# A change to a kernel

A Trainium2 kernel in raw Bass. Each change is traced through the code before it is run; then its result is given, and at the end why.

## The inputs

From the reference program:

~~~python
kernel_name = 'mk_gnn_resnorm_d1_gnn_r8_35aaa1'
_drawn_inputs = setup_inputs
def setup_inputs(seed: int=0):
    np.random.seed(seed)
    _w = jnp.asarray
    def _rec_inputs():
        import jax
        import jax.numpy as jnp
        _gk = jax.random.key(seed)
        x = -0.0005121 + 1.001 * jax.random.normal(jax.random.fold_in(_gk, 1), (6250, 64), jnp.float32)
        src = jax.random.randint(jax.random.fold_in(_gk, 2), (200000,), 0, 6250, jnp.int32)
        dst = jax.random.randint(jax.random.fold_in(_gk, 3), (200000,), 0, 6250, jnp.int32)
        _o = jnp.argsort(dst, stable=True)
        src = src[_o]
        dst = dst[_o]
        edge_attr_64 = -9.77346e-05 + 0.999888 * jax.random.normal(jax.random.fold_in(_gk, 12), (200000, 64), jnp.float32)
        return (x, src, dst, edge_attr_64)
    x, src, dst, edge_attr_64 = _rec_inputs()
    def _L0_gnn_setup():
        import jax, jax.numpy as jnp
        import numpy as np
        N_NODES = 6250
        N_EDGES = 100000
        D_EDGE = 64
        D_NODE = 64
        D_IN = 2 * D_EDGE + D_NODE
        D_HID = 256
        D_OUT = 64
        key = jax.random.key(seed)
        ks = jax.random.split(key, 6)
        node_feat = jax.random.normal(ks[0], (N_NODES, D_NODE), dtype=jnp.float32)
        edge_feat = jax.random.normal(ks[1], (N_EDGES, D_EDGE), dtype=jnp.float32)
        senders = jax.random.randint(ks[2], (N_EDGES,), 0, N_NODES, dtype=jnp.int32)
        receivers = jax.random.randint(ks[3], (N_EDGES,), 0, N_NODES, dtype=jnp.int32)
        W1 = jax.random.normal(ks[4], (D_IN, D_HID), dtype=jnp.float32) * (1.0 / np.sqrt(D_IN))
        b1 = jnp.zeros((D_HID,), dtype=jnp.float32)
        W2 = jax.random.normal(ks[5], (D_HID, D_OUT), dtype=jnp.float32) * (1.0 / np.sqrt(D_HID))
        b2 = jnp.zeros((D_OUT,), dtype=jnp.float32)
        return {'node_feat': node_feat, 'edge_feat': edge_feat, 'senders': senders, 'receivers': receivers, 'W1': W1, 'b1': b1, 'W2': W2, 'b2': b2}
    _L0_gnn_all = _L0_gnn_setup()
    _L0_gnn_in = {k: v for k, v in _L0_gnn_all.items() if k in ('W1', 'b1', 'W2', 'b2')}
    del _L0_gnn_all
    return {'x': x, 'src': src, 'dst': dst, 'edge_attr_64': edge_attr_64, 'L0_gnn_W1': _L0_gnn_in['W1'], 'L0_gnn_b1': _L0_gnn_in['b1'], 'L0_gnn_W2': _L0_gnn_in['W2'], 'L0_gnn_b2': _L0_gnn_in['b2']}
def setup_inputs(seed=0):
    import zlib
    import numpy as np
    out = dict(_drawn_inputs(seed))
    spreads = {'L0_gnn_b1': (0.0, 0.355), 'L0_gnn_b2': (0.0, 0.281)}
    factors = {}
    for name, (base, spread) in spreads.items():
        noise = np.random.default_rng([zlib.crc32(name.encode()), seed]).standard_normal(out[name].shape)
        drawn = base * np.exp(spread * noise) if base else spread * noise
        out[name] = jnp.asarray(drawn.astype(out[name].dtype))
    for name, factor in factors.items():
        out[name] = (out[name] * factor).astype(out[name].dtype)
    return out
~~~

## The kernel

This version passes the check below. Parts that the changes do not touch are left out, as marked.

~~~python
from contextlib import ExitStack
import concourse.bass as bass
from concourse import mybir
from concourse.alu_op_type import AluOpType as ALU
N_NODES = 6250
N_EDGES = 200000
D = 64
D_HID = 256
P = 128
EPS = 1e-05
COLS = 16
QUAD = 4
# ... lines 13 to 23 left out
assert N_CHUNKS % 2 == 0 and LAST_EDGES % HALF == 0 and PAD <= LAST_EDGES and 0 < LAST_PARTS < P
# ... lines 25 to 28 left out
assert TABLE_ROWS >= N_NODES + P and TABLE_ROWS % P == 0
# ... lines 30 to 33 left out
assert NT % (2 * GT) == 0
FIRST = 2
MINIS = 3
MINI = 4
SHARE = MINIS * MINI
SHARE_FROM = COLS - SHARE
SLOTS = P // 2
GROUP_NODES = 448
SLOT_GROUPS = -(-N_NODES // GROUP_NODES)
NODE_PAIRS = SLOT_GROUPS // 2
PAIR_NODES = 2 * GROUP_NODES
SLOT_COLS = SLOT_GROUPS * SLOTS
# ... lines 46 to 48 left out
SHARE_CHUNKS = N_CHUNKS - FIRST - SUMS
SHARE_PAIRS = SHARE_CHUNKS // 2
TILES = SHARE_CHUNKS * MINIS
# ... lines 52 to 59 left out
for u in range(SUMS + 1):
    lo, hi = max(a for a in SUM_AT if a <= u), min(a for a in SUM_AT if a >= u)
    SUM_FROM.append(SUM_AT[lo] + (SUM_AT[hi] - SUM_AT[lo]) * (u - lo) // max(1, hi - lo) // 2 * 2)
assert len(GROUP_ENDS) == NODE_PAIRS - 1 and SUM_FROM == sorted(SUM_FROM)
# ... lines 64 to 75 left out
BATCHES_OF_RANKS = 2
BATCH_CHUNKS = SHARE_CHUNKS // BATCHES_OF_RANKS
BATCH_TILES = BATCH_CHUNKS * MINIS
RANKS = SLOT_GROUPS * BATCH_TILES
assert SLOT_GROUPS % 2 == 0 and PAIR_NODES == SLOT_COLS and SHARE_CHUNKS % BATCHES_OF_RANKS == 0
assert FIRST % 2 == 0 and SHARE_CHUNKS % 2 == 0 and TILES % ROUND == 0 and OH_BUFS % ROUND == 0 and TILES % 2 == 0 and RANKS <= 4 * 512
assert NODE_PAIRS % 2 == 1 and SLOT_GROUPS * GROUP_NODES <= TABLE_ROWS
assert SHARE_FROM == QUAD == OUT_TABLES and COLS % OUT_TABLES == 0
CODE = 0x3000
POW = 60
def build(nc, x, src, dst, edges, w1, b1, w2, b2, consts, out):
# ... lines 87 to 92 left out
    fp16 = mybir.dt.float16
# ... lines 94 to 96 left out
    with ExitStack() as ctx:
        def sb(name, shape, dt=fp32):
            return ctx.enter_context(nc.sbuf_tensor(name, shape, dt))
        def ps(name, shape):
            return ctx.enter_context(nc.psum_tensor(name, shape, fp32))
        def sem(name):
            return ctx.enter_context(nc.semaphore(name))
        cst = sb("cst", [P, 3 * P + 4 + SLOT_COLS + NODE_PAIRS + SLOT_GROUPS])
        ident = cst[:, 0:P]
# ... lines 106 to 112 left out
        group_slot = cst[:, 3 * P + 3 + SLOT_COLS + NODE_PAIRS:3 * P + 3 + SLOT_COLS + NODE_PAIRS + SLOT_GROUPS]
        minus_limit = cst[:, 3 * P + 3 + SLOT_COLS + NODE_PAIRS + SLOT_GROUPS:]
        iota_h = sb("iota_h", [P, SLOT_COLS], fp16)
        iota_rows = sb("iota_rows", [P, HOT // HOT_ROW, HOT_ROW + 2], fp16)
        above_bf = sb("above_bf", [P, P], bf16)
        nothing = sb("nothing", [P, 6 * D], bf16)
        ones_bf = sb("ones_bf", [P, P], bf16)
        slot = sb("slot", [P, SHARE_CHUNKS + 1, SHARE])
        share_nodes = sb("share_nodes", [P, SHARE_CHUNKS + 1, SHARE, 2], bf16)
        fullest = sb("fullest", [P, 1])
        over = sb("over", [P, 2])
# ... lines 124 to 129 stand in the diff
        cols_code = [sb(f"cols_code{n}", [P, N_CHUNKS, COLS], i16) for n in range(2)]
        cols_f = [sb(f"cols_f{n}", [P, N_CHUNKS, COLS]) for n in range(2)]
        lowest = sb("lowest", [N_CHUNKS, HALVES])
        highest = sb("highest", [N_CHUNKS, HALVES])
        wide = sb("wide", [N_CHUNKS, HALVES])
        diag = sb("diag", [N_CHUNKS, HALVES, N_CHUNKS])
        base = sb("base", [P, HALVES, N_CHUNKS])
        rel = sb("rel", [P, N_CHUNKS, COLS], bf16)
        win_at = sb("win_at", [1, 1 + N_CHUNKS, HALVES], i32)
# ... lines 139 to 164 left out
        with ExitStack() as early:
# ... lines 166 to 168 left out
            share_f = sb_early("share_f", [P, MINI, TILES])
            node_i = sb_early("node_i", [P, MINI, TILES], i32)
            slot_row = sb_early("slot_row", [1, SLOT_GROUPS, BATCH_TILES], bf16)
            from_group = sb_early("from_group", [P, MINI, SLOT_GROUPS + 1, BATCH_TILES], bf16)
            in_group = sb_early("in_group", [P, MINI, SLOT_GROUPS, BATCH_TILES], bf16)
            before = sb_early("before", [P, MINI, SLOT_GROUPS, BATCH_TILES], bf16)
            counts = sb_early("counts", [P, SLOT_GROUPS, BATCH_TILES], bf16)
            with ExitStack() as first:
                rows_i = [first.enter_context(nc.sbuf_tensor("rows_i0", [N_CHUNKS, CHUNK], i32)), rows_i1]
                rows_f = [first.enter_context(nc.sbuf_tensor(f"rows_f{n}", [N_CHUNKS, CHUNK], fp32)) for n in range(2)]
# ... lines 179 to 187 stand in the diff
                return middle.enter_context(nc.sbuf_tensor(name, shape, dt))
            with ExitStack() as sharing:
                to_slot = [sharing.enter_context(nc.sbuf_tensor(f"to_slot{m}", [P, MINI, SLOT_COLS], bf16)) for m in range(MINIS)]
                slots_out = [sharing.enter_context(nc.sbuf_tensor(f"slots_out{b}", [P, NODE_PAIRS, MINIS, SLOT_W], bf16))
                             for b in range(2)]
            to_node = sb_middle("to_node", [P, OH_BUFS, HOT], bf16)
            apart = sb_middle("apart", [P, APARTS, HOT], bf16)
            slot_rel = [sb_middle(f"slot_rel{r}", [P, PART_TILES]) for r in range(RING)]
            halves_sum = [sb_middle(f"halves_sum{k}", [P, HOT]) for k in range(4)]
            used = (OH_BUFS + APARTS) * HOT // 2 + RING * PART_TILES + 4 * HOT
            sb_middle("end_sharing", [P, MINIS * MINI * SLOT_COLS // 2 + NODE_PAIRS * MINIS * SLOT_W - used])
# ... lines 199 to 208 left out
        sb("room", [P, CHUNK + 2 * MINI * TILES + (3 * MINI * RANKS + MINI * BATCH_TILES + 2 * RANKS) // 2
                    + max(3 * CHUNK, (MINI + 1) * RANKS // 2)])
        psum = ps("psum", [P, 8, 512])
        bank = [psum[:, n, :] for n in range(8)]
        ps_nodes = bank[0]
        ps_pay = bank[1]
        ps_win = [[bank[2 + b][D * h:D * (h + 1), 0:WINDOW] for h in range(HALVES)] for b in range(2)]
        ps_share = bank[4:8]
        ps_y = bank[2:4]
        ps_back = [bank[2 + b][:, 2 * P:4 * P] for b in range(2)]
        ps_hid = [bank[4 + 2 * b:6 + 2 * b] for b in range(2)]
        ps_fold = [bank[n][D:2 * D, 0:HOT] for n in (3, 2)]
        all_ranks = psum[:, 4:8, :].rearrange("p a k -> p (a k)")[:, 0:RANKS]
        s_cst = sem("s_cst")
        s_row = [sem(f"s_row{n}") for n in range(2)]
        s_w = sem("s_w")
        s_x = sem("s_x")
# ... lines 226 to 234 stand in the diff
        s_pad = sem("s_pad")
        s_pre = sem("s_pre")
        s_tp = sem("s_tp")
        s_te = sem("s_te")
        s_b = sem("s_b")
        s_f = [sem(f"s_f{n}") for n in range(2)]
        s_codes = sem("s_codes")
        s_rows_code = [sem(f"s_rows_code{n}") for n in range(2)]
        s_rows_rest = sem("s_rows_rest")
        s_over = sem("s_over")
# ... lines 245 to 291 left out
        s_o = sem("s_o")
        s_y = sem("s_y")
        s_half = sem("s_half")
        s_yT = sem("s_yT")
        s_yTs = sem("s_yTs")
        s_st = sem("s_st")
        s_ag = sem("s_ag")
        s_mv = sem("s_mv")
        s_rs = sem("s_rs")
        s_ln = sem("s_ln")
# ... lines 302 to 311 stand in the diff
            def __init__(self, n, cols=COLS, window=False, share=False, sums=False, only=0):
                self.n, self.cols, self.window, self.share, self.sums, self.only = n, cols, window, share, sums, only
                self.quads = [(QUAD * q, min(QUAD, cols - QUAD * q)) for q in range(-(-cols // QUAD))]
        EARLY = Mode(0, window=True)
        SHARING = Mode(0, SHARE_FROM, window=True, share=True)
        SUMMING = Mode(0, window=True, sums=True)
        BY_DST = Mode(1)
        SHARE_BY_SRC = Mode(0, only=SHARE_FROM)
        END_SHARE = FIRST + SHARE_CHUNKS
        SCATTERED = 16 * ((SHARE_FROM * SHARE_CHUNKS + COLS * (N_CHUNKS - SHARE_CHUNKS)) // OUT_TABLES + 1)
        assert END_SHARE % 2 == 0
# ... lines 323 to 334 left out
        def early_chunks(chunk):
            for b in range(FIRST):
                chunk(b, 0, b, EARLY, None)
        def sharing_loop(e, chunk, apart=0, between=None):
            def pair(i):
                for b in range(2):
                    chunk(2 * i + b + FIRST, i + FIRST // 2, b, SHARING, 2 * i + b)
            with e.Fori(0, SHARE_PAIRS - apart) as i:
                pair(i)
            for i in range(apart):
                between(i)
                pair(SHARE_PAIRS - apart + i)
        def is_final(c):
            return isinstance(c, int) and c == N_CHUNKS - 1
        def summing_loop(e, chunk):
            for u in range(SUMS):
                c = END_SHARE + u
                chunk(c, c // 2, c % 2, SUMMING, u)
# ... lines 353 to 359 left out
        CHUNK_ROUNDS = MINIS * ROUNDS
        BANKS = len(ps_share)
        assert CHUNK_ROUNDS == MINIS * QUADS and ROUNDS % BANKS == 0
# ... lines 363 to 395 left out
        def _(e):
# ... lines 397 to 418 left out
            def step(c, i, b, mode, at):
                if not (isinstance(c, int) and c + 2 >= N_CHUNKS):
                    e.wait_ge(s_rest, c + 3)
                    load_chunk(c + 2, b)
                if mode.share:
                    e.wait_ge(s_slot_ev, CHUNK_ROUNDS * (at + 1) + BANKS)
                    e.dma_start(slot_tab[:, :, bass.ds(at * (MINIS * SLOT_W), MINIS * SLOT_W)].rearrange("g p w -> p g w"),
                                slots_out[b][:, :, :, :].rearrange("p g m w -> p g (m w)")).then_inc(s_slot_out[b], 16)
                if mode is SUMMING:
                    for k in range(RING, PARTS * NODE_PAIRS):
                        if SUM_FROM[at] < first_tile(k - RING + 1) <= SUM_FROM[at + 1]:
                            e.wait_ge(s_tile, first_tile(k - RING + 1) + OH_BUFS)
                            load_part(k // PARTS, k % PARTS)
            for b in range(2):
                load_chunk(b, b)
            early_chunks(step)
# ... lines 435 to 443 left out
            def first_pieces(i):
                assert PART_FROM[RING] <= MINIS * 2 * (SHARE_PAIRS // 2)
# ... lines 446 to 454 left out
            sharing_loop(e, step, apart=RING * PIECES // 2, between=first_pieces)
# ... lines 456 to 461 left out
            summing_loop(e, step)
# ... lines 463 to 473 left out
            e.wait_ge(s_pre, PRE_FLAG)
# ... lines 475 to 503 left out
        def _(e):
# ... lines 505 to 514 left out
            def add_chunk(c, i, b, mode, at):
                e.wait_ge(s_tgt, c + 1)
                for t in range(mode.cols):
# ... lines 518 to 520 left out
                    if mode.window:
# ... lines 522 to 525 left out
                        e.indirect_dma_start(out_tab, at, payload[b][:, t, :], None,
                                             element_offset=k * TABLE_ROWS * D, compute_op=ALU.add).then_inc(s_tab[k], 16)
                    else:
                        e.wait_ge(s_in, 16 * (COLS * (c - N_CHUNKS) + t + 1))
                        e.nop(nofuse=True)
                        e.indirect_dma_start(in_tab if mode is BY_DST else out_tab, at, payload[b][:, t, :], None,
                                             compute_op=ALU.add).then_inc(s_in, 16)
# ... lines 533 to 538 left out
            sharing_loop(e, add_chunk)
# ... lines 540 to 543 left out
            e.wait_ge(s_pre, PRE_FLAG)
# ... lines 545 to 566 left out
        def _(e):
            e.dma_start(cst[:, :], consts).then_inc(s_cst, 16)
            e.wait_ge(s_pre, 1)
            e.sem_inc(s_ev, 2)
            def code_rows(n, q):
                code, own = quad_rows(n, q)
                e.activation(code, own, ACT.Copy, bias=float(CODE)).then_inc(s_rows_code[n], 1)
            for n in range(2):
                e.wait_ge(s_row[n], 64)
                e.activation(rows_f[n][:, :], rows_i[n][:, :], ACT.Copy).then_inc(s_f[n], 1)
                if n == 0:
                    code_rows(0, 0)
            for w, (n, a, z) in enumerate(TBATCH):
                e.wait_ge(s_tp, w + 1)
                e.activation(cols_f[n][:, :, a:z].rearrange("p c j -> p j c"),
                             bank[w % 4][:, 0:(z - a) * N_CHUNKS].rearrange("p (j c) -> p j c", c=N_CHUNKS),
                             ACT.Copy).then_inc(s_te, 1)
            def split_hi(i, c, b):
                e.wait_ge(s_feat[b], 32 * (i + 1))
                e.wait_ge(s_quad, QUADS * c + 1)
                e.activation(parts[b][:, :, 1:1 + D], feat[b][:, :, :], ACT.Copy).then_inc(s_hi, 1)
            def put_nodes(s, b):
                e.activation(parts[b][:, SHARE_FROM:COLS, 1 + 3 * D:1 + SLOT_W],
                             share_nodes[:, bass.ds(s, 1), :, :].rearrange("p a k w -> p (a k) w"),
                             ACT.Copy).then_inc(s_nodes_in, 1)
            def split_mid(c, b):
                e.wait_ge(s_rest, c + 3)
                e.activation(parts[b][:, :, 1 + D:1 + 2 * D], rest[:, :, :], ACT.Copy).then_inc(s_mid, 1)
            def slots(i, s, b, rounds):
                for r in rounds:
# ... lines 597 to 601 left out
                    e.activation(slots_out[b][:, g:g + n, m, :],
                                 ps_share[r % BANKS][:, 0:n * SLOT_W].rearrange("p (g w) -> p g w", w=SLOT_W),
                                 ACT.Copy).then_inc(s_slot_ev, 1)
            def chunk(c, i, b, mode, at, ahead=True):
# ... lines 606 to 609 left out
                for q in range(QUADS):
                    if q < len(mode.quads):
# ... lines 612 to 616 left out
                        e.activation(payload[b][:, t:t + n, :], quad[:, :, 1:D + 1], ACT.Copy)
# ... lines 618 to 625 left out
                    if mode.share:
# ... lines 627 to 629 left out
                        rounds = range(MINIS * q, MINIS * q + MINIS)
# ... lines 631 to 663 left out
            def flush(g):
# ... lines 665 to 668 left out
                for k in range(4):
                    last = e.activation(halves_sum[k][:, :], ps_share[k][:, 0:HOT], ACT.Copy)
                    if k % 2:
                        last.then_inc(s_flush, 1)
            def put_sums(g, h, c):
                e.wait_ge(s_fold, 2 * g + (h + 2))
                e.activation(aggT[D:2 * D, bass.ds(g * PAIR_NODES + GROUP_NODES * h, GROUP_NODES)], ps_fold[c % 2],
                             ACT.Copy).then_inc(s_folded, 1)
            def prologue(pair):
                split_hi(pair, 2 * pair, 0)
                split_mid(2 * pair, 0)
# ... lines 680 to 682 left out
            e.activation(share_f[:, :, :].rearrange("p k (c m) -> p k c m", m=MINIS),
                         cols_f[0][:, FIRST:END_SHARE, SHARE_FROM:COLS].rearrange("p c (m k) -> p k c m", m=MINIS),
                         ACT.Copy).then_inc(s_share_f, 1)
            split_mid(0, 0)
            early_chunks(chunk)
            for q in range(QUADS):
                code_rows(1, q)
            for n in range(BATCHES_OF_RANKS):
                for j, (a, w) in enumerate(RANK_PIECES):
# ... lines 692 to 697 stand in the diff
            summing_loop(e, chunk)
            flush(NODE_PAIRS - 1)
            e.wait_ge(s_pre, PRE_FLAG)
            again = e.value_load(flag_i[0:1, 0:1], min_val=0, max_val=1)
            with e.If(again > 0):
                prologue(PAIRS)
                with e.Fori(PAIRS, 2 * PAIRS - 1) as i:
                    for b in range(2):
                        chunk(2 * i + b, i, b, BY_DST, None)
                for b in range(2):
                    chunk(4 * PAIRS - 2 + b, 2 * PAIRS - 1, b, BY_DST, None, b == 0)
                prologue(2 * PAIRS)
                with e.Fori(2 * PAIRS, 2 * PAIRS + SHARE_PAIRS - 1) as i:
                    for b in range(2):
                        chunk(2 * i + b, i, b, SHARE_BY_SRC, None)
                for b in range(2):
                    chunk(2 * (2 * PAIRS + SHARE_PAIRS - 1) + b, 2 * PAIRS + SHARE_PAIRS - 1, b, SHARE_BY_SRC, None, b == 0)
            def out_of_transposes(g, b):
# ... lines 716 to 719 left out
                e.activation(xT[g % 3][0:rows, 0:cols], bank[b][0:rows, 0:cols], ACT.Copy).then_inc(s_cat, 1)
# ... lines 721 to 754 left out
        def _(e):
            steps = [0]
            def step(ins):
                steps[0] += 1
                ins.then_inc(s_pre, 1)
                e.wait_ge(s_pre, steps[0])
            e.memset(zeros[:, :, :], 0.0).then_inc(s_zero, 1)
            e.memset(ones[:, :], 1.0).then_inc(s_one, 1)
            e.memset(minus_half[:, :], -0.5)
            step(e.memset(win_at[:, :, :], 0))
            for s, first in ((s_wadd, 1), (s_rest, 2), (s_quad, QUADS + 1),
                             (s_tile, OH_BUFS), (s_slot, CHUNK_ROUNDS), (s_slot_ev, BANKS), (s_flush, 2), (s_fold, 1), (s_folded, 1), (s_to_node_act, 1),
                             (s_slot_out[0], 16), (s_slot_out[1], 16)):
# ... lines 768 to 773 stand in the diff
            e.tensor_copy(above_bf[:, :], above)
            e.tensor_tensor(fold_mat[:, :], ident[:, 0:D], ident[:, D:2 * D], ALU.add)
            e.memset(ones_bf[:, :], 1.0)
            e.memset(slot[:, SHARE_CHUNKS, :], -1.0)
            e.memset(share_nodes[:, SHARE_CHUNKS, :, :], 0.0)
            e.memset(nothing[:, :], 0.0)
            e.tensor_copy(slot_row[:, :, :], group_slot[0:1, :].rearrange("p (g a) -> p g a", a=1).to_broadcast(
                [1, SLOT_GROUPS, BATCH_TILES])).then_inc(s_one, 1)
            for b in range(2):
                e.tensor_copy(parts[b][:, :, 0], weight.to_broadcast([P, COLS])).then_inc(s_one, 1)
            e.tensor_scalar(spare_row[:, :], part_no, float(SPARE), None, ALU.add).then_inc(s_one, 1)
            def code_rows(q):
                code, own = quad_rows(0, q)
                e.tensor_scalar(code, own, CODE, None, ALU.add).then_inc(s_rows_rest, 1)
# ... lines 788 to 791 left out
            step(e.tensor_reduce(lowest[:, :], halves, AX.X, ALU.min))
            step(e.tensor_reduce(highest[:, :], halves, AX.X, ALU.max))
            step(e.tensor_tensor(wide[:, :], highest[:, :], lowest[:, :], ALU.subtract))
            step(e.tensor_scalar(wide[:, :], wide[:, :], WINDOW - 0.5, None, ALU.is_gt))
            for h in range(HALVES):
                last = e.tensor_scalar(diag[:, h, :], ident[0:N_CHUNKS, 0:N_CHUNKS], lowest[:, h:h + 1], None, ALU.mult)
            step(last)
# ... lines 799 to 801 left out
            step(e.tensor_scalar(cols_code[0][:, :, :], cols_f[0][:, :, :], float(CODE), None, ALU.add))
            e.wait_ge(s_b, 1)
            lows = HALVES * N_CHUNKS
            step(e.tensor_copy(base[:, :, :].rearrange("p h c -> p (h c)"), bank[7][:, 0:lows]))
            step(e.tensor_copy(win_at[:, 1:, :].rearrange("p c h -> p h c"),
                               bank[7][0:1, 0:lows].rearrange("p (h c) -> p h c", h=HALVES)))
            step(e.tensor_reduce(is_wide[:, :], bank[7][:, lows:lows + HALVES], AX.X, ALU.max))
            step(e.tensor_scalar(is_wide[:, :], is_wide[:, :], 0.5, None, ALU.is_gt))
            step(e.tensor_scalar(shift[:, :], is_wide[:, :], float(1 << 14), None, ALU.mult))
            e.wait_ge(s_te, 2 * BATCHES)
            for h in range(HALVES):
                cols = slice(HALF * h, HALF * (h + 1))
                last = e.scalar_tensor_tensor(rel[:, :, cols], cols_f[1][:, :, cols], shift[:, 0:1],
                                              base[:, h, :].rearrange("p (c k) -> p c k", k=1).to_broadcast(
                                                  [P, N_CHUNKS, HALF]), ALU.add, ALU.subtract)
            step(last)
            assert steps[0] == PRE_EARLY, steps
            def in_groups(n, groups):
                tiles = slice(BATCH_TILES * n, BATCH_TILES * (n + 1))
                for g in groups:
                    last = e.tensor_scalar(from_group[:, :, g, :], share_f[:, :, tiles], float(g * GROUP_NODES), None,
                                           ALU.is_ge)
                return last
            def ranks_ahead(c, q):
# ... lines 826 to 828 left out
                elif (c, q) == (0, 3):
                    e.memset(before[:, 0, :, :], 0.0)
                elif (c, q) == (0, 4):
                    in_groups(0, range(3, 6))
                elif (c, q) == (1, 1):
                    in_groups(0, range(6, 8))
                elif (c, q) == (1, 3):
                    e.memset(from_group[:, :, 0, :], 1.0)
                    e.memset(from_group[:, :, SLOT_GROUPS, :], 0.0)
                    in_groups(0, range(8, 11))
# ... lines 839 to 844 stand in the diff
                for k in range(MINI // 2 * n, MINI // 2 * (n + 1)):
                    e.tensor_copy(by_chunk[:, k, :, :, 0], high[:, k, :, :])
                    last = e.tensor_tensor(by_chunk[:, k, :, :, 1], both[:, k, :, :], high[:, k, :, :], ALU.subtract)
                step(last)
            def ranks():
                for n in range(BATCHES_OF_RANKS):
                    step(in_groups(n, range(11 if n == 0 else 1, SLOT_GROUPS)))
                    step(e.tensor_tensor(in_group[:, :, :, :], from_group[:, :, 0:SLOT_GROUPS, :], from_group[:, :, 1:, :],
                                         ALU.subtract))
                    for k in range(MINI - 1):
                        step(e.tensor_tensor(before[:, k + 1, :, :], before[:, k, :, :], in_group[:, k, :, :], ALU.add))
                    if n > 0:
                        e.wait_ge(s_totals, n)
                    step(e.tensor_tensor(counts[:, :, :], before[:, MINI - 1, :, :], in_group[:, MINI - 1, :, :], ALU.add))
                    assert steps[0] == PRE_GROUPS[n], (n, steps)
                    nodes_of(n)
                    if n == 1:
                        assert steps[0] == PRE_NODES, steps
                        e.wait_ge(s_totals, 2)
                        step(e.tensor_reduce(fullest[0:BATCH_TILES, :], ps_totals, AX.X, ALU.max))
                        step(e.tensor_scalar(over[0:BATCH_TILES, :], fullest[0:BATCH_TILES, :].to_broadcast([BATCH_TILES, 2]),
                                             SLOTS + 0.5, None, ALU.is_gt))
                        assert steps[0] == PRE_OVER, steps
                    e.wait_ge(s_first, len(RANK_PIECES) * (n + 1))
                    step(e.tensor_tensor(place[:, :, :, :].rearrange("p k g t -> p k (g t)"),
# ... lines 870 to 888 stand in the diff
                step(e.tensor_scalar(shift[:, :], shift[:, :], float(1 << 24), None, ALU.mult))
                step(e.tensor_scalar(pair_first, pair_first, shift[:, 0:1], None, ALU.add))
            def split_rest(c, b):
                if not isinstance(c, int) or c > 0:
                    e.wait_ge(s_lo, c)
                e.wait_ge(s_hi, c + 1)
                e.tensor_tensor(rest[:, :, :], feat[b][:, :, :], parts[b][:, :, 1:1 + D],
                                ALU.subtract).then_inc(s_rest, 1)
            def split_lo(c, b):
                e.wait_ge(s_mid, c + 1)
                e.tensor_tensor(parts[b][:, :, 1 + 2 * D:1 + 3 * D], rest[:, :, :],
                                parts[b][:, :, 1 + D:1 + 2 * D], ALU.subtract).then_inc(s_lo, 1)
            def windows(d):
                _, ats = nc.values_load_multi_w_load_instructions(
                    win_at[0:1, bass.ds(d, 1), :].rearrange("p a k -> p (a k)"), engines=[mybir.EngineType.DVE],
                    min_val=0, max_val=N_NODES)
                return ats
            def add_window(c, b, ats, h):
# ... lines 907 to 909 left out
                at = ats[h]
                e.tensor_tensor(aggT[0:D, bass.ds(at, WINDOW)], aggT[0:D, bass.ds(at, WINDOW)],
                                ps_win[1 - b][h], ALU.add).then_inc(s_wadd, 1)
# ... lines 913 to 919 left out
            def to_slots(s, m, columns):
                for k in columns:
# ... lines 922 to 924 left out
                    last = e.tensor_scalar(to_slot[m][:, k, :], iota_h[:, :],
                                           slot[:, bass.ds(s, 1), MINI * m + k:MINI * m + k + 1].rearrange("p a k -> p (a k)"),
                                           None, ALU.is_equal)
                if MINI - 1 in columns:
                    last.then_inc(s_to_slot, 1)
            def relative(g, p):
# ... lines 931 to 933 left out
                e.scalar_tensor_tensor(slot_rel[p % RING][:, 0:n], slots_in[p % RING][:, 0:n, 3 * D],
                                       pair_first[:, bass.ds(g, 1)], slots_in[p % RING][:, 0:n, 3 * D + 1],
                                       ALU.subtract, ALU.add).then_inc(s_slot_rel, 1)
# ... lines 937 to 958 left out
            def targets(c, b, d, mode):
# ... lines 960 to 963 left out
                ins = e.scalar_tensor_tensor(target[b][:, first:n], again_sign[b][:, first:n], spare_row[:, 0:1],
                                             cols_f[mode.n][:, bass.ds(d, 1), first:n].rearrange("p a j -> p (a j)"),
                                             ALU.mult, ALU.max)
# ... lines 967 to 980 left out
            def summing_chunk(c, i, b, mode, u):
# ... lines 982 to 984 left out
                ats = windows(c)
                e.wait_ge(s_quad, QUADS * c + 1)
                for q in range(QUADS):
# ... lines 988 to 992 left out
                    if q == 1:
                        for h in range(HALVES):
                            add_window(c, b, ats, h)
                    if q == QUADS - 1:
# ... lines 997 to 999 left out
                        if ahead:
                            split_lo(c + 1, 1 - b)
# ... lines 1002 to 1008 left out
                    if q == 0 and ahead:
                        split_rest(c + 1, 1 - b)
            def sharing_chunk(c, i, b, mode, s):
                ats = windows(c)
# ... lines 1013 to 1016 left out
                to_slots(s, 1, range(MINI))
                to_slots(s, 2, (0, 1))
                targets(c, b, c, mode)
                split_rest(c + 1, 1 - b)
                add_window(c, b, ats, 0)
                to_slots(s, 2, (2,))
                add_window(c, b, ats, 1)
                to_slots(s, 2, (3,))
                to_slots(s + 1, 0, (0,))
                split_lo(c + 1, 1 - b)
                to_slots(s + 1, 0, (1, 2, 3))
            def chunk(c, i, b, mode, at, d=None, ahead=True):
                if mode.share:
                    sharing_chunk(c, i, b, mode, at)
                    return
                d = c if d is None else d
                if mode.sums:
# ... lines 1034 to 1040 stand in the diff
                        same_nodes(c, b, d, mode, q)
                    if mode.window and q == 0:
                        for h in range(HALVES):
                            hot(b, d, h)
                    if ahead and q == 0:
                        split_rest(c + 1, 1 - b)
                    if mode.window and q in (1, 2):
                        add_window(c, b, ats, q - 1)
                    if ahead and q == 2:
                        split_lo(c + 1, 1 - b)
                    if mode is EARLY:
                        ranks_ahead(c, q)
                targets(c, b, d, mode)
                if mode is EARLY:
                    ranks_ahead(c, QUADS)
# ... lines 1056 to 1068 stand in the diff
                add_window(N_CHUNKS, 0, ats, h)
            again = e.value_load(flag_i[0:1, 0:1], min_val=0, max_val=1)
            with e.If(again > 0):
                e.tensor_scalar(cols_code[1][:, :, :], cols_f[1][:, :, :], float(CODE), None, ALU.add).then_inc(s_codes, 1)
                e.wait_ge(s_codes, 1)
                prologue(2 * PAIRS)
                with e.Fori(PAIRS, 2 * PAIRS - 1) as i:
                    for b in range(2):
                        chunk(2 * i + b, i, b, BY_DST, None, 2 * i + b - N_CHUNKS)
                pad(4 * PAIRS - 1)
                for b in range(2):
                    chunk(4 * PAIRS - 2 + b, 2 * PAIRS - 1, b, BY_DST, None, N_CHUNKS - 2 + b, b == 0)
                prologue(4 * PAIRS)
                with e.Fori(2 * PAIRS, 2 * PAIRS + SHARE_PAIRS - 1) as i:
                    for b in range(2):
                        chunk(2 * i + b, i, b, SHARE_BY_SRC, None, 2 * i + b - (2 * N_CHUNKS - FIRST))
                for b in range(2):
                    c = 2 * (2 * PAIRS + SHARE_PAIRS - 1) + b
                    chunk(c, 0, b, SHARE_BY_SRC, None, c - (2 * N_CHUNKS - FIRST), b == 0)
                e.wait_ge(s_wadd, HALVES * (N_CHUNKS + 1) + 2)
                with e.Fori(0, N_TILES) as i:
                    e.wait_ge(s_inT, i + 1)
                    cols = aggT[0:D, bass.ds(i * P, P)]
                    e.scalar_tensor_tensor(cols, bank[0][0:D, 0:P], is_wide[0:D, 0:1], cols, ALU.mult, ALU.add).then_inc(s_ina, 1)
# ... lines 1093 to 1096 left out
            def sum_tables(g, b):
                n = tiles_in(g)
                e.wait_ge(s_load[b], 16 * OUT_TABLES * (g // 2 + 1))
                e.tensor_tensor(tabs[b][:, 0:2, 0:n * D], tabs[b][:, 0:2, 0:n * D], tabs[b][:, 2:4, 0:n * D],
                                ALU.add).then_inc(s_half, 1)
# ... lines 1102 to 1104 left out
                e.tensor_tensor(tab_sum[b][:, 0:n * D], tabs[b][:, 0, 0:n * D], tabs[b][:, 1, 0:n * D],
                                ALU.add).then_inc(s_sum, 1)
            def add_tables(g, b):
# ... lines 1108 to 1113 left out
                for h in range(sides):
                    at = aggT[D:2 * D, g * (GT * P) + h:g * (GT * P) + n * P:sides]
                    last = e.tensor_tensor(at, at, bank[b][D * h:D * (h + 1), 2 * P:2 * P + cols], ALU.add)
                last.then_inc(s_added, 1)
            def group(g, b):
# ... lines 1119 to 1122 left out
                if g < GROUPS:
                    back = ps_back[b][:, 0:2 * P].rearrange("p (t h d) -> p h t d", h=2, d=D)
                    mine, own = (v.rearrange("p (h t) d -> p h t d", h=2) for v in (y[b], tile_cols(xs, g, n)))
                    e.tensor_tensor(mine, own, back, ALU.add).then_inc(s_y, 1)
                else:
                    e.tensor_tensor(y[b][:, 0:1, :], tile_cols(xs, g, n),
                                    ps_back[b][:, 0:D].rearrange("p (t d) -> p t d", d=D), ALU.add).then_inc(s_y, 1)
# ... lines 1130 to 1138 left out
                e.tensor_scalar(var_eps[:, 0:n], mv[:, 0:n, 1], EPS, None, ALU.add).then_inc(s_ag, 1)
# ... lines 1140 to 1144 left out
                for t in range(n):
                    last = e.tensor_scalar(tile_cols(xs, g, n)[:, t, :], y[b][:, t, :], mv[:, t, 0:1], rstd[:, t:t + 1],
                                           ALU.subtract, ALU.mult)
# ... lines 1148 to 1155 left out
        def _(e):
            for w, (n, a, z) in enumerate(TBATCH):
# ... lines 1158 to 1163 left out
                for j in range(a, z):
                    last = e.transpose(bank[w % 4][:, (j - a) * N_CHUNKS:(j - a + 1) * N_CHUNKS],
                                       rows_f[n][:, j // HALF * HALF_EDGES + j % HALF:(j // HALF + 1) * HALF_EDGES:HALF], ident[0:N_CHUNKS, 0:N_CHUNKS])
                last.then_inc(s_tp, 1)
            e.wait_ge(s_one, 6)
            e.wait_ge(s_pre, PRE_WIDE)
            lows = HALVES * N_CHUNKS
            e.matmul(bank[7][:, 0:lows], ones[0:N_CHUNKS, :], diag[:, :, :].rearrange("p h c -> p (h c)"), start=True, stop=True)
            e.matmul(bank[7][:, lows:lows + HALVES], ones[0:N_CHUNKS, :], wide[:, :], start=True, stop=True).then_inc(s_b, 1)
            e.wait_ge(s_te, 2 * BATCHES)
            e.wait_ge(s_pre, PRE_EARLY)
            def ranks():
                flat = counts[:, :, :].rearrange("p g t -> p (g t)")
                first_slots = slot_row[:, :, :].rearrange("p g t -> p (g t)")
                for n in range(BATCHES_OF_RANKS):
                    e.wait_ge(s_pre, PRE_GROUPS[n])
                    e.wait_ge(s_first, len(RANK_PIECES) * n)
                    for j, (a, w) in enumerate(RANK_PIECES):
                        e.matmul(bank[4 + j][:, 0:w], above_bf[:, :], flat[:, a:a + w], start=True, stop=False)
                        e.matmul(bank[4 + j][:, 0:w], ones_bf[0:1, :], first_slots[:, a:a + w], start=False,
                                 stop=True).then_inc(s_ranks, 1)
                    for g in range(SLOT_GROUPS):
# ... lines 1186 to 1194 stand in the diff
                e.nop(nofuse=True)
                for j in range(HALF):
                    for k in range(3):
                        for h in range(HALVES):
                            t = HALF * h + j
                            last = e.matmul(ps_win[b][h], parts[b][:, t, 1 + k * D:1 + (k + 1) * D], onehot[b][:, t // 2, :, t % 2],
                                            start=(j == 0 and k == 0), stop=(j == HALF - 1 and k == 2))
                last.then_inc(s_quad, QUADS)
            def spread(d, q, n):
# ... lines 1204 to 1206 left out
            def slot_round(s, b, r):
# ... lines 1208 to 1211 left out
                if first == 0:
                    e.wait_ge(s_to_slot, MINIS * s + m + 1)
                for g in range(first, min(first + 2, NODE_PAIRS)):
                    o = g % 2 * SLOT_W
                    for k in range(MINI):
                        last = e.matmul(ps_share[r % BANKS][:, o:o + SLOT_W], to_slot[m][:, k, g * P:(g + 1) * P],
                                        parts[b][:, SHARE_FROM + MINI * m + k, 1:], start=(k == 0), stop=(k == MINI - 1))
# ... lines 1219 to 1254 left out
            def chunk(c, i, b, mode, at, d=None):
# ... lines 1256 to 1260 left out
                for q in range(QUADS):
# ... lines 1262 to 1282 left out
                    if mode.share:
                        for r in range(MINIS * q, MINIS * q + MINIS):
# ... lines 1285 to 1295 left out
            e.matmul(bank[3][:, 0:WINDOW], nothing[:, 0:P], nothing[:, 0:WINDOW], start=True, stop=True)
# ... lines 1297 to 1299 left out
            early_chunks(chunk)
            ranks()
            sharing_loop(e, chunk)
            summing_loop(e, chunk)
            again = e.value_load(flag_i[0:1, 0:1], min_val=0, max_val=1)
            with e.If(again > 0):
                e.wait_ge(s_codes, 1)
                e.wait_ge(s_rows_code[1], QUADS)
                with e.Fori(PAIRS, 2 * PAIRS) as i:
                    for b in range(2):
                        chunk(2 * i + b, i, b, BY_DST, None, 2 * i + b - N_CHUNKS)
                with e.Fori(2 * PAIRS, 2 * PAIRS + SHARE_PAIRS) as i:
                    for b in range(2):
                        chunk(2 * i + b, i, b, SHARE_BY_SRC, None, 2 * i + b - (2 * N_CHUNKS - FIRST))
                with e.Fori(0, N_TILES) as i:
# ... lines 1315 to 1317 left out
                    e.transpose(bank[0][0:D, 0:P], in_now[:, :], ident).then_inc(s_inT, 1)
            def x_turned(g, b):
# ... lines 1320 to 1324 left out
                for k in range(turns):
                    last = e.transpose(bank[b][0:D * sides, k:turns * P:turns],
                                       tile_cols(xs, g, n)[:, 2 * k:2 * k + sides, :].rearrange("p t d -> p (t d)"), ident)
                last.then_inc(s_xt, 1)
            def sum_turned(g, b):
# ... lines 1330 to 1333 left out
                for k in range(turns):
                    last = e.transpose(bank[b][0:D * sides, 2 * P + k:2 * P + turns * P:turns],
                                       tab_sum[b][:, P * k:P * k + D * sides], ident)
# ... lines 1337 to 1370 left out
            def back(g, b):
                e.wait_ge(s_yTs, g + 1)
                if g < GROUPS:
                    for t in range(2):
                        last = e.transpose(ps_back[b][:, P * t:P * (t + 1)], yT[b][:, P * t:P * (t + 1)], ident)
                else:
                    last = e.transpose(ps_back[b][:, 0:D], yT[b][0:D, 0:P], ident[0:D, 0:D])
# ... lines 1378 to 1410 left out
def kernel(x, src, dst, edge_attr_64, L0_gnn_W1, L0_gnn_b1, L0_gnn_W2, L0_gnn_b2):
# ... lines 1412 to 1415 left out
    consts = np.concatenate([np.eye(P, dtype=np.float32), np.tile(part.T, (P, 1)),
# ... lines 1417 to 1419 left out
                             np.tile(np.arange(SLOT_GROUPS) * SLOTS, (P, 1)),
# ... lines 1421 to 1431 left out
~~~

## The check

Each version is built for the chip and then run in the instruction-level simulator with its race detector on. The run must end, and the outputs must be finite and agree with the reference within bounds. A version can fail by a data race, a semaphore race, a deadlock, NaN or inf, wrong values, a read of memory that it has not written, or a refusal by the build. The simulator fills memory that was never written with NaN and refuses most reads of bytes that still belong to an earlier tile.

## Change 1, to the kernel above

~~~diff
--- before.py
+++ after.py
@@ -124,6 +124,7 @@
         is_wide = sb("is_wide", [P, 1])
         spare_row = sb("spare_row", [P, 1])
         ident_bf = sb("ident_bf", [P, P], bf16)
+        ident_h = sb("ident_h", [P, P], fp16)
         ones = sb("ones", [P, P])
         zeros = sb("zeros", [P, 1, TABLE_ROWS // P // ZERO_TIMES * D])
         rows_code = [sb(f"rows_code{n}", [N_CHUNKS, CHUNK], i16) for n in range(2)]
@@ -179,9 +180,6 @@
             place_flat = sb_early("place", [P, MINI, RANKS], fp16)
             place = place_flat[:, :, :].rearrange("p k (g t) -> p k g t", t=BATCH_TILES)
             first_slot = sb_early("first_slot", [P, SLOT_GROUPS, BATCH_TILES], fp16)
-            half_sum = from_group[:, :, 1:8, :].bitcast(fp16)
-            quarter_sum = from_group[:, :, 8:11, :].bitcast(fp16)
-            eighth_sum = from_group[:, :, 11:13, :].bitcast(fp16)
             node_hi_i = place_flat[:, :, 0:2 * TILES].bitcast(i32)
         with ExitStack() as middle:
             def sb_middle(name, shape, dt=fp32):
@@ -226,9 +224,12 @@
         s_xz = sem("s_xz")
         s_share_f = sem("s_share_f")
         RANK_PIECES = [(a, min(512, RANKS - a)) for a in range(0, RANKS, 512)]
+        ps_slot = bank[1][:, 0:MINI * BATCH_TILES].rearrange("p (k t) -> p k t", k=MINI)
         ps_totals = bank[2][0:BATCH_TILES, 0:2 * BATCHES_OF_RANKS * SLOT_GROUPS]
         ps_over = bank[2][:, 2 * BATCHES_OF_RANKS * SLOT_GROUPS:2 * BATCHES_OF_RANKS * SLOT_GROUPS + 2]
         s_first = sem("s_first")
+        s_placed = sem("s_placed")
+        s_slot_rows = sem("s_slot_rows")
         s_totals = sem("s_totals")
         s_one = sem("s_one")
         s_zero = sem("s_zero")
@@ -302,10 +303,11 @@
         s_out = sem("s_out")
         PRE_WIDE = 6
         PRE_EARLY = 13
-        PRE_GROUPS = (19, 34)
-        PRE_NODES = 36
-        PRE_OVER = 38
-        PRE_FLAG = 47
+        PRE_GROUPS = (19, 33)
+        PRE_NODES = 35
+        PRE_OVER = 37
+        PRE_PLACES = (23, 38)
+        PRE_FLAG = 45
         W_LOADS = 7
         block = ctx.enter_context(nc.Block())
         class Mode:
@@ -692,6 +694,11 @@
                     e.wait_ge(s_ranks, len(RANK_PIECES) * n + j + 1)
                     e.activation(first_slot[:, :, :].rearrange("p g t -> p (g t)")[:, a:a + w], all_ranks[:, a:a + w],
                                  ACT.Copy).then_inc(s_first, 1)
+                by_chunk = slot[:, BATCH_CHUNKS * n:BATCH_CHUNKS * (n + 1), :].rearrange("p c (m k) -> p k c m", m=MINIS)
+                for k in range(MINI):
+                    e.wait_ge(s_placed, MINI * n + k + 1)
+                    e.activation(by_chunk[:, k, :, :], ps_slot[:, k, :].rearrange("p (c m) -> p c m", m=MINIS),
+                                 ACT.Copy).then_inc(s_slot_rows, 1)
             e.wait_ge(s_pre, PRE_NODES)
             put_nodes(0, 0)
             sharing_loop(e, chunk)
@@ -768,6 +775,7 @@
                 e.sem_inc(s, first)
             e.wait_ge(s_cst, 16)
             e.tensor_copy(ident_bf[:, :], ident).then_inc(s_one, 1)
+            e.tensor_copy(ident_h[:, :], ident)
             e.tensor_copy(iota_twice[:, :, :], iota[:, 0:WINDOW].rearrange("p (n k) -> p n k", k=1).to_broadcast([P, WINDOW, 2]))
             e.tensor_copy(iota_h[:, :], iota_slots)
             e.tensor_copy(iota_rows[:, :, 0:HOT_ROW], iota_slots[:, 0:HOT].rearrange("p (a k) -> p a k", k=HOT_ROW))
@@ -839,6 +847,8 @@
             def nodes_of(n):
                 if n == 0:
                     step(e.tensor_copy(node_i[:, :, :], share_f[:, :, :]))
+                else:
+                    e.wait_ge(s_placed, MINI * n)
                 step(e.tensor_scalar(node_hi_i[:, :, :], node_i[:, :, :], 0x1F80, None, ALU.bitwise_and))
                 by_chunk = share_nodes[:, 0:SHARE_CHUNKS, :, :].rearrange("p c (m k) w -> p k c m w", m=MINIS)
                 high, both = (v[:, :, :].rearrange("p k (c m) -> p k c m", m=MINIS) for v in (node_hi_i, node_i))
@@ -870,19 +880,13 @@
                                          before[:, :, :, :].rearrange("p k g t -> p k (g t)"),
                                          first_slot[:, :, :].rearrange("p (a g) t -> p a (g t)", a=1).to_broadcast(
                                              [P, MINI, RANKS]), ALU.add))
-                    step(e.tensor_tensor(place[:, :, :, :], place[:, :, :, :], in_group[:, :, :, :], ALU.mult))
-                    step(e.tensor_tensor(half_sum, place[:, :, 0:7, :], place[:, :, 7:14, :], ALU.add))
-                    step(e.tensor_tensor(quarter_sum, half_sum[:, :, 0:3, :], half_sum[:, :, 3:6, :], ALU.add))
-                    e.tensor_tensor(eighth_sum[:, :, 0, :], quarter_sum[:, :, 0, :], quarter_sum[:, :, 1, :], ALU.add)
-                    step(e.tensor_tensor(eighth_sum[:, :, 1, :], quarter_sum[:, :, 2, :], half_sum[:, :, 6, :], ALU.add))
-                    by_chunk = slot[:, BATCH_CHUNKS * n:BATCH_CHUNKS * (n + 1), :].rearrange("p c (m k) -> p k c m", m=MINIS)
-                    eighths = [eighth_sum[:, :, h, :].rearrange("p k (c m) -> p k c m", m=MINIS) for h in range(2)]
+                    assert steps[0] == PRE_PLACES[n], (n, steps)
                     for k in range(MINI):
-                        last = e.tensor_tensor(by_chunk[:, k, :, :], eighths[0][:, k, :, :], eighths[1][:, k, :, :], ALU.add)
-                    step(last)
-            def flags():
+                        step(e.tensor_tensor(place[:, k, :, :], place[:, k, :, :], in_group[:, k, :, :], ALU.mult))
+            def flag_seen():
                 e.wait_ge(s_over, 1)
                 step(e.tensor_scalar(shift[:, :], ps_over[:, 0:1], 0.5, None, ALU.is_gt))
+            def flags():
                 step(e.tensor_tensor(shift[:, :], shift[:, :], is_wide[:, :], ALU.max))
                 step(e.tensor_copy(flag_i[:, :], shift[:, :]))
                 assert steps[0] == PRE_FLAG, steps
@@ -1034,7 +1038,7 @@
                     summing_chunk(c, i, b, mode, at)
                     return
                 if mode.window:
-                    ats = windows(c)
+                    ats = ahead_windows.pop() if ahead_windows else windows(c)
                     e.wait_ge(s_quad, QUADS * c + 1)
                 for q in range(QUADS):
                     if q < len(mode.quads):
@@ -1056,13 +1060,19 @@
             def prologue(c):
                 split_rest(c, 0)
                 split_lo(c, 0)
-            prologue(0)
+            ahead_windows = []
+            split_rest(0, 0)
+            ahead_windows.append(windows(0))
+            split_lo(0, 0)
             early_chunks(chunk)
             ranks()
             e.memset(xs[96:P, NT, :], 0.0).then_inc(s_xz, 1)
+            flag_seen()
+            e.wait_ge(s_slot_rows, MINI)
             to_slots(0, 0, range(MINI))
+            e.wait_ge(s_slot_rows, MINI * BATCHES_OF_RANKS)
+            sharing_loop(e, chunk)
             flags()
-            sharing_loop(e, chunk)
             summing_loop(e, chunk)
             ats = windows(N_CHUNKS)
             for h in range(HALVES):
@@ -1186,9 +1196,18 @@
                         k = 2 * (SLOT_GROUPS * n + g)
                         last = e.matmul(ps_totals[:, k:k + 2], counts[:, g, :], ones_bf[:, 0:2], start=True, stop=True)
                     last.then_inc(s_totals, 1)
-                e.wait_ge(s_pre, PRE_OVER)
-                e.matmul(ps_over, ones[0:BATCH_TILES, :], over[0:BATCH_TILES, :], start=True, stop=True).then_inc(s_over, 1)
+                    if n == BATCHES_OF_RANKS - 1:
+                        e.wait_ge(s_pre, PRE_OVER)
+                        e.matmul(ps_over, ones[0:BATCH_TILES, :], over[0:BATCH_TILES, :], start=True, stop=True).then_inc(s_over, 1)
+                    for k in range(MINI):
+                        e.wait_ge(s_pre, PRE_PLACES[n] + k + 1)
+                        e.wait_ge(s_slot_rows, max(1, MINI * (n - 1) + k + 1)) if n else None
+                        for g in range(SLOT_GROUPS):
+                            last = e.matmul(ps_slot[:, k, :], ident_h[:, :], place[:, k, g, :], start=(g == 0),
+                                            stop=(g == SLOT_GROUPS - 1))
+                        last.then_inc(s_placed, 1)
                 e.wait_ge(s_first, len(RANK_PIECES) * BATCHES_OF_RANKS)
+                e.wait_ge(s_slot_rows, MINI * BATCHES_OF_RANKS)
             def sum_windows(c, b):
                 e.wait_ge(s_hot, HALVES * (c + 1))
                 e.wait_ge(s_wadd, HALVES * c + 2)
~~~

### Trace

1. The hunks, in order.
- New SBUF tensor `ident_h` [128,128] fp16.
- The views `half_sum`, `quarter_sum`, `eighth_sum` of `from_group` are removed.
- New `ps_slot` in `bank[1]`, columns 0:MINI*BATCH_TILES; new semaphores `s_placed`, `s_slot_rows`.
- Step constants: `PRE_GROUPS = (19, 33)`, nodes 35, over 37, `PRE_PLACES = (23, 38)`, flag 45.
- ScalarE copies `ps_slot[:, k, :]` into `slot` after `s_placed`, and increments `s_slot_rows`.
- VectorE fills `ident_h` from `ident`.
- `nodes_of(1)` waits on `s_placed`.
- The sum tree is replaced by four per-k multiplies; `flag_seen` is split off from `flags`.
- `windows(0)` is loaded ahead.
- `flags()` moves after `sharing_loop`; two `s_slot_rows` waits are added.
- TensorE sums `place[:, k, g, :]` over g into `ps_slot[:, k, :]`; the `ps_over` matmul moves into batch 1.

2. Step counts on `s_pre`. From `PRE_EARLY = 13`, batch 0: `in_groups` 14, `in_group` 15, three `before` steps 16 to 18, `counts` 19. `nodes_of(0)` adds 20, 21, 22, and the `place` add is 23 = `PRE_PLACES[0]`. The multiplies are 24 to 27. Batch 1: 28, 29, 30 to 32, `counts` 33; `nodes_of(1)` 34, 35; `fullest` 36, `over` 37; the add 38; multiplies 39 to 42. `flag_seen` is 43 and `flags` 44, 45. Every assert agrees. TensorE's wait `PRE_PLACES[n] + k + 1` gives 24 to 27 and 39 to 42, each the multiply of that k.

3. Sizes. `SLOT_GROUPS` is 14. The tiling asserts bound `RANKS <= 2048`, so `BATCH_TILES <= 146`; `SUMS` is left out, so the exact width is not formed. If `BATCH_TILES` exceeds 128, `ps_totals = bank[2][0:BATCH_TILES, ...]` would exceed 128 partitions, so it is at most 128 and `ps_slot` fits 512 columns. `ident_h` adds 256 bytes per partition; the total cannot be formed. Operands are fp16 by fp16 from SBUF into fp32 PSUM, legal for TensorE. The values are below about 900 plus ranks, one nonzero term per sum, exact in fp16 as before.

4. `ident_h` before its first read. It is written by VectorE ahead of the `slot_row` and `parts` copies that increment `s_one`, and many `step` waits follow on the same strict-FIFO queue. TensorE first reads it after `s_pre >= 24`. It is ordered in the same way as `above_bf`, through later completions on that engine.

5. `place` reuse. `node_hi_i` aliases `place_flat`. `nodes_of(1)` writes it only after `e.wait_ge(s_placed, MINI * n)`, which is 4, the last batch-0 read by TensorE. The batch-1 add at step 38 follows that wait. Closed by that line.

6. Does `ps_slot` keep TensorE and ScalarE apart? All four k pieces lie in `bank[1]`, on all 128 partitions. Batch 0, TensorE:
- k=0: waits `s_pre >= 24`, no `s_slot_rows` wait (`if n else None`), 14 matmuls, `s_placed` = 1.
- k=1: waits `s_pre >= 25` only, then writes columns BATCH_TILES:2*BATCH_TILES of bank 1.

ScalarE, k=0: `e.wait_ge(s_placed, MINI * n + k + 1)` is 1, then it reads `ps_slot[:, 0, :]` and increments `s_slot_rows` to 1. TensorE's k=1 matmuls wait on nothing that follows from that read: step 25 is a VectorE multiply that depends on neither that ScalarE read nor `s_slot_rows`. The same holds for k=1 against k=2, and k=2 against k=3.

In batch 1 the wait is `max(1, MINI * (n - 1) + k + 1)`: 1, 2, 3, 4 for k = 0 to 3. That orders the rewrite of piece k after the batch-0 read of the same piece only. The write of k=0 may overlap the batch-0 reads of k=1 to 3. The write of k=1 needs `s_slot_rows >= 2`, while the read of batch-1 k=0 is increment 5, so these two are unordered too.

The Trainium skill, PSUM — Partial Sum Buffer, states that two engines on one bank and quadrant collide whether or not the columns are disjoint, and that guarding goes by bank and quadrant rather than by address. The bytes are disjoint and each byte is ordered, but the bank is not. The overlap is the likely schedule: 14 matmuls of k=1 start just as ScalarE is released for k=0. This is an unordered TensorE write and ScalarE read of bank 1.

7. Written-bits. The groups run one after another: k's group closes at g=13 before `start=(g == 0)` of k+1. A start clears bits and not data, so finished pieces stay readable. No wrong sum follows.

8. `bank[1]` is also `ps_pay`. TensorE writes `ps_slot` after `early_chunks`; ScalarE's payload copies of chunk 1 precede its `first_slot` copies in queue order. TensorE's k=0 matmuls follow step 24, which follows step 23 and its wait on `s_first`. That chain puts the payload reads first. Afterwards, TensorE's `e.wait_ge(s_slot_rows, MINI * BATCHES_OF_RANKS)` (8) holds the sharing chunks until the last read. Both ends close.

9. `slot` readers. `to_slots(0, 0, ...)` reads chunk 0 after `s_slot_rows >= 4`, all of batch 0. The loop follows `s_slot_rows >= 8`. Ordered.

10. Cycles in `ranks`. TensorE batch 1 waits on 33, which VectorE reaches after `s_totals >= 1`, given earlier. VectorE waits `s_placed >= 4`, given before TensorE's batch 1. `s_totals >= 2` precedes TensorE's wait on 37. ScalarE's batch-0 copies need only `s_placed`. `s_over` comes before `flag_seen`. No cycle appears.

11. The moved `flags()`. `flag_seen` reads `ps_over` in bank 2 at step 43; the sharing loop's `ps_win` writes in bank 2 depend on VectorE work of chunk 2, whose waits are partly left out. The printed waits on `PRE_FLAG` stand after the sharing loops on the DMA queues and after `summing_loop` on ScalarE, so the later increment blocks nothing there. TensorE's `value_load(flag_i...)` has no printed wait next to it; its summing chunk lines are left out. `shift` is not rewritten in the printed loop.

12. `ahead_windows`. It is defined before the first `chunk` call and popped by chunk 0; chunk 1 finds it empty and loads its own. `win_at` is complete at step 13, earlier.

13. Weighing. Counts, byte-level ordering, space and values close. The one open finding is step 6: TensorE writes piece k+1 of `bank[1]` with no wait on ScalarE's read of piece k, in both batches, and no printed line guards the bank. A detector that compared bytes only would let it through, which leaves some chance of a pass; a bank conflict counts as a data race, and it is unordered on every schedule. The forecast is a data race on PSUM bank 1.

Verdict before the run: it fails with a data race (chance of passing: 22 in 100).

### Result

The version failed with a data race.

~~~text
PsumBankConflict: PSUM bank conflict (core 0): Activation READ(psum) and the earlier PE WRITE(psum) both use PSUM bank 1, partitions 0-31, and nothing orders them: the earlier instruction is PE instruction #286 and engine Activation is only synchronized with PE instructions through #272.
Prior Instruction I-11363 :  PE Matmult out=[dt.float32@psum_set+629:[[4096, 128], [1, 117]]] in=[dt.float16@place_set+3159:[[6552, 128], [1, 117]], dt.float16@ident_h_set:[[128, 128], [1, 128]]] start_tensor_calc=False stop_tensor_calc=True tile_size=(128, 128) tile_position=(0, 0)  update:S[s_placed]++1
Current Instruction I-3005 : ACT Activation wait:S[s_placed]>=1 out=[dt.float32@slot_set:[[948, 128], [4, 117]]] in=[dt.float32@psum_set+512:[[4096, 128], [1, 117]], 0, 1, 0] func=ActivationFunctionType.Copy  update:S[s_slot_rows]++1
~~~

## Trying a fix

Step 6 found it. PE instruction #286 writes piece 1 (`psum_set+629`) while Activation reads piece 0 (`psum_set+512`, 117 columns) of bank 1, synchronized only through #272. Every piece's first matmul must wait for all earlier ScalarE reads, in both batches.

~~~diff
--- before.py
+++ after.py
@@ -1202,5 +1202,5 @@
                     for k in range(MINI):
                         e.wait_ge(s_pre, PRE_PLACES[n] + k + 1)
-                        e.wait_ge(s_slot_rows, max(1, MINI * (n - 1) + k + 1)) if n else None
+                        e.wait_ge(s_slot_rows, MINI * n + k) if n or k else None
                         for g in range(SLOT_GROUPS):
                             last = e.matmul(ps_slot[:, k, :], ident_h[:, :], place[:, k, g, :], start=(g == 0),
~~~

Piece k of batch n is the read numbered `MINI * n + k + 1`, so waiting for `MINI * n + k` completes every earlier read of bank 1 before the next write; ScalarE already waits for each write. ScalarE's reads need only `s_placed`, already given, so no cycle arises. The remaining risk lies behind the first fault: TensorE now reads `place` while VectorE moves on, and memory shared with left-out tensors or the moved `flags()` could show another race. Chance of passing: 77 in 100.

The patched version passed the check.

The run confirms the cure in the simulator; the patched version was not run on a chip. It keeps the change and gives up the overlap of TensorE's next piece with ScalarE's read of the last. "Every piece's first matmul must wait" is too wide: piece 0 of batch 0 has no earlier `ps_slot` read, and piece 0 of batch 1 was already ordered through `s_first`, so its wait for 4 is redundant.

## Why change 1 failed

The deciding rule comes from the message and from the Trainium skill, PSUM — Partial Sum Buffer, which agree: two engines in one bank and quadrant must be ordered, even on disjoint columns. Before the change VectorE summed `place` in SBUF, so no such pair existed.

A run on a chip could go wrong too (not tried): the same page reports a collision error and wrong read data when such accesses overlap.

The trace in hindsight. Step 6 decided it and named the pair in the message. Two sentences of step 6 are false: a batch-1 rewrite is ordered after all four batch-0 reads, not after that of the same piece only, and so the batch-1 write of k=0 cannot overlap the batch-0 reads of k=1 to 3. It waits for step 39, which follows step 38 and VectorE's wait for `s_first >= 8`, and ScalarE makes its batch-1 `first_slot` copies only after its four batch-0 reads of `ps_slot`. The other batch-1 claim, the k=1 write against the batch-1 k=0 read, holds; the patched version orders that pair by waiting for 5. The message settles the width left open in step 3: `BATCH_TILES` is 117, so four pieces take 468 of 512 columns. It settles the doubt of step 13: for two engines in PSUM the detector goes by bank and quadrant, not by bytes only. Step 11 rested on left-out lines; the patched version keeps the moved `flags()` and `flag_seen`, which clears them in the simulator only.

To carry over. When a change packs several matmul outputs into one PSUM bank on the same 32-partition quadrants and another engine evacuates them piece by piece, check that the write of each piece is ordered with the reads of all the others; per-piece semaphores order bytes, not the bank.
